# Full-height contraction for the tail block in the packed path's aggregation matmuls, with its padding, clears and ordering

A Trainium2 kernel in raw Bass, reviewed for correctness before it was run.

## The reference

~~~python
import numpy as np
import jax
import jax.numpy as jnp
def _softmax(x, axis=-1):
    return jax.nn.softmax(x, axis=axis)
def _gelu(x):
    return jax.nn.gelu(x, approximate=True)
def _silu(x):
    return jax.nn.silu(x)
def _sigmoid(x):
    return jax.nn.sigmoid(x)
def _layernorm(x, axis=-1, eps=1e-05):
    m = jnp.mean(x, axis=axis, keepdims=True)
    v = jnp.var(x, axis=axis, keepdims=True)
    return (x - m) / jnp.sqrt(v + eps)
def _scatter_add(tgt, idx, src, axis=0):
    return tgt.at[idx].add(src)
def _segment_sum(src, seg, n):
    return jax.ops.segment_sum(src, seg, n)
kernel_name = 'mk_adj_resnorm_d2_adj_r2_7188f0'
def setup_inputs(seed: int=0):
    np.random.seed(seed)
    _w = jnp.asarray
    def _rec_inputs():
        import jax
        import jax.numpy as jnp
        _gk = jax.random.key(seed)
        x = -0.0002037 + 1 * jax.random.normal(jax.random.fold_in(_gk, 1), (5000, 128), jnp.float32)
        _a = jax.random.bernoulli(jax.random.fold_in(_gk, 2), 0.0032, (5000, 5000))
        _a = jnp.logical_or(_a, jnp.swapaxes(_a, -1, -2))
        _a = jnp.logical_or(_a, jnp.eye(5000, dtype=bool))
        _af = _a.astype(jnp.float32)
        adj = _af
        return (x, adj)
    x, adj = _rec_inputs()
    def _L0_gnn_setup():
        import jax, jax.numpy as jnp
        import numpy as np
        N = 5000
        F = 128
        C = 16
        AL = 0.1
        EPS = 1e-12
        key = jax.random.key(seed)
        k1, k2, k3, k4 = jax.random.split(key, 4)
        A = (jax.random.uniform(k1, (N, N)) > 0.99).astype(jnp.float32)
        x = jax.random.normal(k2, (N, F), dtype=jnp.float32)
        h0 = jax.random.normal(k3, (N, F), dtype=jnp.float32)
        labels = jax.random.randint(k4, (N,), 0, C)
        y = jax.nn.one_hot(labels, C, dtype=jnp.float32)
        return {'input': x, 'A': A, 'h0': h0, 'y': y}
    _L0_gnn_all = _L0_gnn_setup()
    _L0_gnn_in = {k: v for k, v in _L0_gnn_all.items() if k in ('h0', 'y')}
    del _L0_gnn_all
    def _L1_gnn_setup():
        import jax, jax.numpy as jnp
        import numpy as np
        N = 3072
        HID = 128
        T = 350
        DENSITY = 0.05
        key = jax.random.key(seed)
        k1, k2, k3, k4, k5, k6 = jax.random.split(key, 6)
        h = jax.random.normal(k1, (N, HID), dtype=jnp.float32)
        a = jax.random.uniform(k2, (N, N), dtype=jnp.float32)
        mask = jax.random.uniform(k3, (N, N)) < DENSITY
        adj = jnp.where(mask, a, 0.0)
        simlar = jax.random.normal(k4, (N, N), dtype=jnp.float32)
        s = 1.0 / np.sqrt(HID)
        W_proj = jax.random.uniform(k5, (HID, HID), minval=-s, maxval=s, dtype=jnp.float32)
        b_proj = jnp.zeros((HID,), dtype=jnp.float32)
        W_gcn = jax.random.uniform(k6, (HID, HID), minval=-s, maxval=s, dtype=jnp.float32)
        b_gcn = jnp.zeros((HID,), dtype=jnp.float32)
        return {'h': h, 'adj': adj, 'simlar': simlar, 'W_proj': W_proj, 'b_proj': b_proj, 'W_gcn': W_gcn, 'b_gcn': b_gcn}
    _L1_gnn_all = _L1_gnn_setup()
    _L1_gnn_in = {k: v for k, v in _L1_gnn_all.items() if k in ('W_proj', 'b_proj', 'W_gcn', 'b_gcn')}
    del _L1_gnn_all
    return {'x': x, 'adj': adj, 'L0_gnn_h0': _L0_gnn_in['h0'], 'L0_gnn_y': _L0_gnn_in['y'], 'L1_gnn_W_proj': _L1_gnn_in['W_proj'], 'L1_gnn_b_proj': _L1_gnn_in['b_proj'], 'L1_gnn_W_gcn': _L1_gnn_in['W_gcn'], 'L1_gnn_b_gcn': _L1_gnn_in['b_gcn']}
def reference(x, adj, L0_gnn_h0, L0_gnn_y, L1_gnn_W_proj, L1_gnn_b_proj, L1_gnn_W_gcn, L1_gnn_b_gcn):
    import jax
    import jax.numpy as jnp
    def _L0_gnn_ref(input, A, h0, y):
        import jax, jax.numpy as jnp
        import numpy as np
        N = 5000
        F = 128
        C = 16
        AL = 0.1
        EPS = 1e-12
        adj = A * (y @ y.T)
        row_l1 = jnp.maximum(jnp.sum(jnp.abs(adj), axis=1, keepdims=True), EPS)
        adj = adj / row_l1
        support = adj @ input
        return (1.0 - AL) * support + AL * h0
    def _L1_gnn_ref(h, adj, simlar, W_proj, b_proj, W_gcn, b_gcn):
        import jax, jax.numpy as jnp
        import numpy as np
        N = 3072
        HID = 128
        T = 350
        DENSITY = 0.05
        sim = jnp.tanh(adj * simlar)
        filt = sim * (adj > 0).astype(sim.dtype)
        vals, idx = jax.lax.top_k(filt, T)
        nnz = jnp.sum(filt != 0, axis=1)
        keep = jnp.arange(T)[None, :] < nnz[:, None]
        rows = jnp.arange(filt.shape[0])[:, None]
        new_adj = jnp.zeros_like(filt).at[rows, idx].set(jnp.where(keep, vals, 0.0))
        h2 = jnp.tanh(h @ W_proj + b_proj)
        feat = jax.nn.relu(new_adj @ (h2 @ W_gcn) + b_gcn)
        return feat
    x = _layernorm(x + _L0_gnn_ref(x, adj, L0_gnn_h0, L0_gnn_y), axis=-1)
    x = _layernorm(x + _L1_gnn_ref(x, adj, adj, L1_gnn_W_proj, L1_gnn_b_proj, L1_gnn_W_gcn, L1_gnn_b_gcn), axis=-1)
    return x
_drawn_inputs = setup_inputs
def setup_inputs(seed=0):
    import zlib
    import numpy as np
    out = dict(_drawn_inputs(seed))
    spreads = {'L1_gnn_b_proj': (0.0, 0.1), 'L1_gnn_b_gcn': (0.0, 0.1)}
    factors = {}
    for name, (base, spread) in spreads.items():
        noise = np.random.default_rng([zlib.crc32(name.encode()), seed]).standard_normal(out[name].shape)
        drawn = base * np.exp(spread * noise) if base else spread * noise
        out[name] = jnp.asarray(drawn.astype(out[name].dtype))
    for name, factor in factors.items():
        out[name] = (out[name] * factor).astype(out[name].dtype)
    return out
~~~

## The kernel before

This version passed the check below.

Parts that the change does not touch are left out, as marked.

~~~python
from contextlib import ExitStack
import concourse.bass as bass
from concourse import mybir
P = 128
GROUP = 4
TOPK = 350
ALPHA = 0.1
L1_EPS = 1e-12
LN_EPS = 1e-5
TOP_BIT = 29
PER_BIT = 5
STEPS0 = 8
STEPS1 = 14 + PER_BIT * (TOP_BIT + 1)
ALU = mybir.AluOpType
ACT = mybir.ActivationFunctionType
F32 = mybir.dt.float32
BF16 = mybir.dt.bfloat16
I32 = mybir.dt.int32
F16 = mybir.dt.float16
U16 = mybir.dt.uint16
F8 = mybir.dt.float8e4
AX = mybir.AxisListType
BITS = 16
HALF_BITS = BITS // 2
ONE_BIT = 6
ONE_PAIR = (1 << ONE_BIT) * 0x0101
LOW = 2048.0
HUGE = 2.0 ** 63
PART_MAX = 32768.0
def packed_path(nc, x, adj, h0, y, w_proj, b_proj, w_gcn, b_gcn, out, flag):
    N, F = x.shape
    C = y.shape[1]
    FULL = N // P
    TAIL = N - FULL * P
    NB = FULL + 1
    LAST = NB - 1
    WORDS = P // BITS
    HB = (NB + 1) // 2
    HALF = [slice(0, HB * P), slice(HB * P, N)]
    PARTS = 2 * F + 2
    CHECKS = 11
    EARLY = NB - 4
    CUT = (EARLY // 12, EARLY // 5, EARLY * 4 // 7)
    LAG = 7
    assert F == P and 0 < TAIL <= 2 * WORDS and C == BITS and FULL % 2 == 1 and FULL > LAG
    assert NB * WORDS <= 512 and NB % 4 == 0
    def block(t):
        return LAST if isinstance(t, int) and t == 0 else t - 1
    def rows_in(b):
        return TAIL if isinstance(b, int) and b == LAST else P
    def rows_of(t):
        return rows_in(block(t))
    def at(a, b, m):
        if isinstance(b, int):
# ... lines 55 to 75 left out
    with ExitStack() as ctx:
        def sb(name, shape, dt=F32):
            return ctx.enter_context(nc.sbuf_tensor(name, shape, dt))
        def ps(name, shape, dt=F32):
            return ctx.enter_context(nc.psum_tensor(name, shape, dt))
        def sem(name):
            return ctx.enter_context(nc.semaphore(name))
        ident = sb("ident", [P, P])
        ident_b = sb("ident_b", [P, P], BF16)
        pack = sb("pack", [P, WORDS], BF16)
        ones = sb("ones", [P, P])
        consts = sb("consts", [P, 7])
# ... lines 88 to 96 left out
        x_parts = sb("x_parts", [P, NB, PARTS], F16)
        f_parts = sb("f_parts", [P, NB, PARTS], F16)
        a_words = sb("a_words", [P, NB, NB * WORDS], U16)
        g_words = sb("g_words", [P, NB, NB * WORDS], U16)
        setup = f_parts[:, :, :].rearrange("p b f -> p (b f)").bitcast(BF16)
        y2_t = setup[0:2 * C, 0:N]
        y2 = setup[:, N:N + NB * 2 * C].rearrange("p (b c) -> p b c", b=NB)
        y_halves = setup[:, N + NB * 2 * C:N + 2 * NB * 2 * C].rearrange("p (b c) -> p b c", b=NB)
        y_packed = sb("y_packed", [2 * C, NB * WORDS], BF16)
        a_rows = [[sb(f"a_rows{p}{h}", [P, HB * P]) for h in range(2)] for p in range(2)]
        LANES = P // 2
        turned_more = a_rows[0][0][:, 0:HB * P // 2].bitcast(U16).rearrange("p (b i) -> p b i", b=NB)
        a_bits = [sb(f"a_bits{h}", [P, HB * P], BF16) for h in range(2)]
        count_out = sb("count_out", [P, HB * P], BF16)
        turned = sb("turned", [P, 2, NB, LANES], U16)
        x_work = sb("x_work", [P, NB // 2 * F])
        even_odd = sb("even_odd", [P, 3])
        x_rest = x_work[:, :]
        X_HALF = (slice(0, NB // 2), slice(NB // 2, NB))
        same_class = sb("same_class", [P, NB * WORDS], U16)
        h0_rows = [sb(f"h0_rows{p}", [P, F]) for p in range(2)]
        h0_part = sb("h0_part", [P, F])
        xh = [sb(f"xh{p}", [P, F]) for p in range(2)]
        z_high = sb("z_high", [P, F])
        low_feat = sb("low_feat", [P, F])
        feat = sb("feat", [P, F])
        z = [sb(f"z{p}", [P, F]) for p in range(2)]
        stats = sb("stats", [P, 6])
        rs = sb("rs", [P, 4])
        mean_var = [sb(f"mean_var{p}", [P, 2]) for p in range(2)]
        var_eps = sb("var_eps", [P, 1])
        rstd = [sb(f"rstd{p}", [P, 1]) for p in range(2)]
        xn = [sb(f"xn{p}", [P, F]) for p in range(2)]
        xn_t = sb("xn_t", [F, P])
        h2_t = sb("h2_t", [F, P])
        f_rest = sb("f_rest", [P, F])
        zeros_in = sb("zeros_in", [P, 2 * NB])
        degree = sb("degree", [P, NB])
        x_sums = sb("x_sums", [P, NB])
        f_sums = sb("f_sums", [P, NB])
        square_out = sb("square_out", [P, F], BF16)
        need = sb("need", [P, NB])
        chk = sb("chk", [P, NB])
        holds = sb("holds", [P, 6, NB])
        good = sb("good", [P, 1])
        words = [ps(f"words{p}", [P, 512]) for p in range(2)]
        acc = [ps(f"acc{p}", [P, 512]) for p in range(2)]
        xnt_acc = ps("xnt_acc", [P, 512])
        proj_acc = ps("proj_acc", [P, 512])
        feat_acc = ps("feat_acc", [P, 512])
        y_turned = [a[0:2 * C, 0:2 * P].bitcast(BF16) for a in (proj_acc, feat_acc)]
        gram = [acc[0], acc[1], xnt_acc, proj_acc]
        s_const = sem("s_const")
        s_in = {n: sem(f"s_in_{n}") for n in ("y", "yt", "x", "xt", "wp", "wg", "bp", "bg")}
        s_cleared = sem("s_cleared")
        s_y = sem("s_y")
        s_parity = sem("s_parity")
        s_yt = sem("s_yt")
        s_yt_sb = sem("s_yt_sb")
        s_yp = sem("s_yp")
        s_yp_sb = sem("s_yp_sb")
        s_gram = sem("s_gram")
        s_gram_act = sem("s_gram_act")
        s_gram_dve = sem("s_gram_dve")
        s_bias = sem("s_bias")
        s_bias_sb = sem("s_bias_sb")
        s_xhigh = sem("s_xhigh")
        s_xrest = sem("s_xrest")
        s_xlow = sem("s_xlow")
        s_rows = [[sem(f"s_rows{p}{h}") for h in range(2)] for p in range(2)]
        s_h0 = [sem(f"s_h0{p}") for p in range(2)]
        s_bits = sem("s_bits")
        s_counted = sem("s_counted")
        s_packed = sem("s_packed")
        s_words = sem("s_words")
        s_masked = sem("s_masked")
        s_unpacked = sem("s_unpacked")
        s_acc = sem("s_acc")
        s_zhigh = sem("s_zhigh")
        s_lowfeat = sem("s_lowfeat")
        s_measured = sem("s_measured")
        s_h0part = sem("s_h0part")
        s_vareps = sem("s_vareps")
        s_floor = sem("s_floor")
        s_inverse = sem("s_inverse")
        s_z = sem("s_z")
        s_bn = sem("s_bn")
        s_biased = sem("s_biased")
        s_tanh1 = sem("s_tanh1")
        s_half = sem("s_half")
        s_xh = sem("s_xh")
        s_stats = sem("s_stats")
        s_rstd = sem("s_rstd")
        s_xn = sem("s_xn")
        s_kept = sem("s_kept")
        s_xnt = sem("s_xnt")
        s_xnt_sb = sem("s_xnt_sb")
        s_proj = sem("s_proj")
        s_h2 = sem("s_h2")
        s_feat = sem("s_feat")
        s_high = sem("s_high")
        s_rest = sem("s_rest")
        s_flow = sem("s_flow")
        s_passed = sem("s_passed")
# ... lines 201 to 205 left out
        s_flag = sem("s_flag")
        def turned_at(n, par):
            return turned_more if isinstance(n, int) and n == NB + 2 else turned[:, par, :, :]
        def block_view(a):
            return a[0:FULL * P, :].rearrange("(b p) f -> p b f", p=P)
        GRAM = (range(NB // 2 + 4), range(NB // 2 + 4, NB))
        GRAM_DVE = [b for b in range(NB) if b < NB // 4 or b % 2 or b in GRAM[1][:4]]
        GRAM_ACT = [b for b in range(NB) if b not in GRAM_DVE]
# ... lines 214 to 216 left out
        def copy_gram(copy, eng, b):
            eng.wait_ge(s_gram, b + 1)
            k = rows_in(b)
            copy(g_words[0:k, :, b * WORDS:(b + 1) * WORDS],
                 gram[b % 4][0:k, 0:NB * WORDS].rearrange("p (i w) -> p i w", w=WORDS))\
                .then_inc(gram_copied(b)[0], 1)
        engines = ctx.enter_context(nc.Block())
        @engines.sync
        def _(sp):
# ... lines 226 to 240 left out
            sp.dma_start(y_nat[:, 0:FULL, :], block_view(y)).then_inc(s_in["y"], 16)
            sp.wait_ge(s_cleared, 1)
            sp.dma_start(y_nat[0:TAIL, FULL, :], y[FULL * P:N, :]).then_inc(s_in["yt"], 16)
            load_rows(0, 0, 0)
# ... lines 245 to 265 left out
        def _(pool):
# ... lines 267 to 276 left out
            for bit in range(BITS):
                pool.affine_select(out=pack[:, :], in_=pack[:, :], compare_op=ALU.not_equal,
                                   fill=float(1 << bit),
                                   base=-(bit % HALF_BITS * 2 * WORDS + bit // HALF_BITS), pattern=[[-2, WORDS]],
                                   channel_multiplier=1).then_inc(s_const, 1)
                pool.wait_ge(s_const, 11 + bit)
# ... lines 283 to 301 left out
            def step(t, par, pair):
                odd = (par + 1) % 2
                if valid(t - 7):
                    m = rows_of(t - 7)
                    pool.wait_ge(s_rest, t - 6)
                    pool.tensor_tensor(at_cols(f_parts, block(t - 7), m, F, 2 * F), f_rest[0:m, :],
                                       low_scale[0:m, :].to_broadcast([m, F]), ALU.mult)\
                        .then_inc(s_flow, 1)
# ... lines 310 to 327 left out
                                   low_scale.to_broadcast([P, NB // 2 * F]), ALU.mult).then_inc(s_xlow, 1)
            steps(pool, step, LAG)
            def step1(t, par, pair):
                if valid(t - 2):
                    inverse_std(t + (NB - 2), par, rows_of(t - 2))
            steps(pool, step1, 2)
        @engines.tensor
        def _(pe):
            pe.wait_ge(s_const, 10)
            pe.wait_ge(s_y, 1)
            for b in range(NB):
                if b >= 8 and b % 4 == 0:
                    pe.wait_ge(s_yt_sb, b // 4 - 1)
                m = rows_in(b)
                tr = pe.transpose(y_turned[b // 4 % 2][:, (b % 4) * P:(b % 4) * P + m], y2[0:m, b, :],
                                  ident_b[0:m, 0:m])
                if b % 4 == 3 or b == LAST:
                    tr.then_inc(s_yt, 1)
            pe.wait_ge(s_const, 10 + BITS)
            pe.wait_ge(s_y, 2)
            for b in range(NB):
                mm = pe.matmul(xnt_acc[0:2 * C, b * WORDS:(b + 1) * WORDS], y_halves[:, b, :],
                               pack[:, :], start=True, stop=True)
            mm.then_inc(s_yp, 1)
            pe.wait_ge(s_yp_sb, 1)
            def gram_words(part):
                for b in part:
                    if b >= 4:
                        pe.wait_ge(*gram_copied(b - 4))
                    k = rows_in(b)
                    pe.matmul(gram[b % 4][0:k, 0:NB * WORDS], y2_t[:, b * P:b * P + k], y_packed[:, :],
                              start=True, stop=True).then_inc(s_gram, 1)
            def pack_rows(t, par, m, h):
                pe.wait_ge(s_bits, t * 2 + h + 1)
                if h == 0 and (not isinstance(t, int) or t >= 2):
                    pe.wait_ge(s_words, t - 1)
                for b in range(h * HB, HB if h == 0 else NB):
                    k = rows_in(b)
                    c = b * P - HALF[h].start
                    mm = pe.matmul(words[par][0:k, b * WORDS:(b + 1) * WORDS],
                                   a_bits[h][0:m, c:c + k], pack[0:m, :], start=True, stop=True)
                mm.then_inc(s_packed, 1)
            def multiply_ready(n, par):
                pe.wait_ge(s_unpacked, n + 1)
                if not isinstance(n, int) or n >= 2:
                    pe.wait_ge(s_z, n - 1)
            def multiply_blocks(n, par, m, parts, blocks, first=False, last=False):
                for b in blocks:
                    k = rows_in(b)
                    mm = pe.matmul(acc[par][0:m, 0:PARTS],
                                   turned_at(n, par)[0:k, b, :].bitcast(F8)[:, 0:m], parts[0:k, b, :],
                                   start=first and b == blocks[0], stop=last and b == blocks[-1])
                if last:
                    mm.then_inc(s_acc, 1)
            def multiply(n, par, m, parts, h):
                if h == 0:
                    multiply_ready(n, par)
                    if isinstance(n, int) and n == 0:
                        pe.wait_ge(s_xlow, 2)
                        pe.wait_ge(s_gram_act, len(GRAM_ACT))
                        pe.wait_ge(s_gram_dve, len(GRAM_DVE))
                multiply_blocks(n, par, m, parts, range(h * HB, HB if h == 0 else NB), h == 0, h == 1)
            def early(t, lo, hi):
                if lo == 0:
                    multiply_ready(t + NB, t)
                    pe.wait_ge(s_cleared, 3)
                    pe.wait_ge(s_flow, EARLY)
                multiply_blocks(t + NB, t, rows_of(t), f_parts, [block(u) for u in range(lo, hi)], lo == 0)
            def step(t, par, pair):
                odd = (par + 1) % 2
                if valid(t):
                    pack_rows(t, par, rows_of(t), 0)
                if valid(t - 5):
                    m5 = rows_of(t - 5)
                    pe.wait_ge(s_xn, t - 4)
                    pe.transpose(xnt_acc[:, 0:m5], xn[odd][0:m5, :], ident[0:m5, 0:m5]).then_inc(s_xnt, 1)
                if valid(t - 2):
                    multiply(t - 2, par, rows_of(t - 2), x_parts, 0)
                if valid(t - 6):
                    m6 = rows_of(t - 6)
                    pe.wait_ge(s_in["wg"], 16)
                    pe.wait_ge(s_bias_sb, 1)
                    pe.wait_ge(s_h2, t - 5)
                    if not isinstance(t, int) or t >= 7:
                        pe.wait_ge(s_rest, t - 6)
                    pe.matmul(feat_acc[0:m6, 0:F], h2_t[:, 0:m6], wg[:, :], start=True, stop=True)\
                        .then_inc(s_feat, 1)
                if isinstance(t, int) and t == NB + 4:
                    early(1, 0, CUT[0])
                if isinstance(t, int) and t == LAST:
                    multiply(t - 2, par, rows_of(t - 2), x_parts, 1)
                if valid(t):
                    pack_rows(t, par, rows_of(t), 1)
                if valid(t - 5):
                    pe.wait_ge(s_in["wp"], 16)
                    pe.wait_ge(s_xnt_sb, t - 4)
                    if not isinstance(t, int) or t >= 6:
                        pe.wait_ge(s_h2, t - 5)
                    pe.matmul(proj_acc[:, 0:m5], wp[:, :], xn_t[:, 0:m5], start=True, stop=True)\
                        .then_inc(s_proj, 1)
                if valid(t - 2) and not (isinstance(t, int) and t == LAST):
                    multiply(t - 2, par, rows_of(t - 2), x_parts, 1)
                if isinstance(t, int) and t == NB + 2:
                    early(0, 0, EARLY // 2)
                if isinstance(t, int) and t == NB + 3:
                    early(0, EARLY // 2, EARLY)
                if isinstance(t, int) and t == NB + 4:
                    early(1, CUT[0], CUT[1])
                if isinstance(t, int) and t == NB + 5:
                    early(1, CUT[1], CUT[2])
            def bias():
# ... lines 439 to 443 left out
            def step1(t, par, pair):
                if isinstance(t, int) and t < 2:
                    if t == 1:
                        early(1, CUT[2], EARLY)
                    multiply_blocks(t + NB, par, rows_of(t), f_parts,
                                    [block(u) for u in range(EARLY, NB)], last=True)
                    return
                for h in range(2):
                    multiply(t + NB, par, rows_of(t), f_parts, h)
            steps(pe, step1, 0)
            pe.wait_ge(s_good, CHECKS)
# ... lines 455 to 457 left out
        def _(act):
            act.wait_ge(s_const, 8)
            act.activation(tanh1, ones[:, 0:1], ACT.Tanh).then_inc(s_tanh1, 1)
            act.wait_ge(s_cleared, 2)
            def gram_copies(part):
                for b in part:
# ... lines 464 to 469 left out
                gram_copies(GRAM[0])
            def count_zeros(t, par, pair, h, m):
                act.wait_ge(s_rows[par][h], pair * 16 + 16)
                w = HALF[h].stop - HALF[h].start
                col = zeros_in[0:m, bass.ds(t * 2 + h, 1)]
                act.wait_ge(s_counted, t * 2 + h)
                act.activation(count_out[0:m, 0:w], a_rows[par][h][0:m, 0:w], ACT.Relu,
                               bias=ones[0:m, 0:1], scale=-HUGE,
                               accum_out=col).then_inc(s_counted, 1)
            def measure(parts, sums, t, n):
                m = rows_of(t)
                if not isinstance(n, int) or n >= 1:
                    act.wait_ge(s_measured, n)
                if isinstance(n, int) and n == 0:
                    act.wait_ge(s_xhigh, 1)
                act.activation(square_out[0:m, :], at_cols(parts, block(t), m, 0, F), ACT.Square,
                               scale=1.0 / PART_MAX, accum_out=sums[0:m, bass.ds(t, 1)])\
                    .then_inc(s_measured, 1)
            def step(t, par, pair):
                odd = (par + 1) % 2
                if valid(t - 1):
                    act.wait_ge(s_packed, t * 2)
                    act.activation(at(a_words, block(t - 1), P), words[odd][:, 0:NB * WORDS], ACT.Copy)\
                        .then_inc(s_words, 1)
                if valid(t - 6):
                    m6 = rows_of(t - 6)
                    act.wait_ge(s_in["bp"], 16)
                    act.wait_ge(s_proj, t - 5)
                    if not isinstance(t, int) or t >= 7:
                        act.wait_ge(s_feat, t - 6)
                    act.activation(h2_t[:, 0:m6], proj_acc[:, 0:m6], ACT.Tanh, bias=bp_col[:, :])\
                        .then_inc(s_h2, 1)
                if valid(t):
                    count_zeros(t, par, pair, 0, rows_of(t))
                if valid(t - 5):
                    m5 = rows_of(t - 5)
                    act.wait_ge(s_xnt, t - 4)
                    if not isinstance(t, int) or t >= 6:
                        act.wait_ge(s_proj, t - 5)
                    act.activation(xn_t[:, 0:m5], xnt_acc[:, 0:m5], ACT.Copy).then_inc(s_xnt_sb, 1)
                if valid(t):
                    count_zeros(t, par, pair, 1, rows_of(t))
                if valid(t - 1):
                    measure(x_parts, x_sums, t - 1, t - 1)
                if valid(t - 6):
                    act.wait_ge(s_feat, t - 5)
                    act.activation(at_cols(f_parts, block(t - 6), m6, 0, F), feat_acc[0:m6, 0:F], ACT.Copy)\
                        .then_inc(s_high, 1)
            steps(act, step, LAG, {0: high_parts, 1: lambda: gram_copies(GRAM[1])})
            act.wait_ge(s_high, NB)
            steps(act, lambda t, par, pair: measure(f_parts, f_sums, t, t + NB), 0)
        @engines.vector
        def _(dve):
            dve.memset(y_nat[:, FULL, :], 0.0)
            dve.memset(xs[:, FULL, :], 0.0).then_inc(s_cleared, 1)
            for p in range(2):
                dve.memset(words[p][:, LAST * WORDS:NB * WORDS], 0.0)
            dve.memset(g_words[:, :, LAST * WORDS:NB * WORDS], 0)
            dve.memset(zeros_in[:, :], N / 2)
            for a in (degree, x_sums, f_sums):
                dve.memset(a[:, :], 0.0)
            dve.memset(x_parts[:, :, 2 * F], 1.0)
            dve.memset(x_parts[:, :, 2 * F + 1], LOW)
            dve.memset(a_words[:, :, LAST * WORDS:NB * WORDS], 0).then_inc(s_cleared, 1)
            dve.wait_ge(s_in["y"], 16)
            dve.wait_ge(s_in["yt"], 16)
            dve.wait_ge(s_cleared, 2)
            dve.tensor_copy(y2[:, :, 0:C], y_nat[:, :, :])
            dve.tensor_copy(y2[:, :, C:2 * C], y_nat[:, :, :]).then_inc(s_y, 1)
            dve.wait_ge(s_const, 10 + BITS)
            dve.tensor_reduce(even_odd[:, 2:3], pack[:, :], AX.X, ALU.add).then_inc(s_parity, 1)
            dve.wait_ge(s_parity, 1)
            dve.tensor_scalar(even_odd[:, 0:1], even_odd[:, 2:3], float(1 << HALF_BITS), None,
                              ALU.is_lt).then_inc(s_parity, 1)
            dve.tensor_scalar(even_odd[:, 1:2], even_odd[:, 2:3], float(1 << HALF_BITS), None,
                              ALU.is_ge).then_inc(s_parity, 1)
            dve.wait_ge(s_parity, 3)
            dve.tensor_scalar(y_halves[:, :, 0:C], y_nat[:, :, :], even_odd[:, 0:1], None, ALU.mult)
            dve.tensor_scalar(y_halves[:, :, C:2 * C], y_nat[:, :, :], even_odd[:, 1:2], None,
                              ALU.mult).then_inc(s_y, 1)
            for g in range(-(-NB // 4)):
                dve.wait_ge(s_yt, g + 1)
                w = min((g + 1) * 4 * P, N) - g * 4 * P
                dve.tensor_copy(y2_t[:, g * 4 * P:g * 4 * P + w],
                                y_turned[g % 2][:, 0:w]).then_inc(s_yt_sb, 1)
            dve.wait_ge(s_yp, 1)
            dve.tensor_copy(y_packed[:, :], xnt_acc[0:2 * C, 0:NB * WORDS]).then_inc(s_yp_sb, 1)
            def gram_copies(part):
                for b in part:
                    if b in GRAM_DVE:
                        copy_gram(dve.tensor_copy, dve, b)
            def bias():
                dve.wait_ge(s_bias, 1)
                dve.tensor_copy(bg_all[:, :], feat_acc[:, 0:F]).then_inc(s_bias_sb, 1)
            def feature_ones():
                dve.memset(f_parts[:, :, 2 * F], 1.0)
                dve.memset(f_parts[:, :, 2 * F + 1], LOW).then_inc(s_cleared, 1)
            k = [0]
            def done(ins):
                k[0] += 1
                ins.then_inc(s_good, 1)
                dve.wait_ge(s_good, k[0])
            def check_y_sums():
                done(dve.tensor_reduce(chk[:, :], y_nat[:, :, :], AX.X, ALU.add))
                done(dve.tensor_scalar(holds[:, 1, :], chk[:, :], 1.0, None, ALU.is_le))
            def check_y():
                y_flat = y_nat[:, :, :].rearrange("p b c -> p (b c)")
                done(dve.scalar_tensor_tensor(y_flat, y_flat, 1.0, y_flat, ALU.is_equal, ALU.is_equal))
                done(dve.tensor_reduce(holds[:, 2, :], y_nat[:, :, :], AX.X, ALU.min))
            def check_sums():
                dve.wait_ge(s_measured, 2 * NB)
                done(dve.tensor_scalar(holds[:, 3, :], x_sums[:, :], 1.0, None, ALU.is_le))
                done(dve.tensor_scalar(holds[:, 4, :], f_sums[:, :], 1.0, None, ALU.is_le))
                dve.wait_ge(s_counted, 2 * NB)
                zeros_in_2 = zeros_in[:, :].rearrange("p (b h) -> p b h", h=2)
                done(dve.tensor_tensor(chk[:, :], zeros_in_2[:, :, 0], zeros_in_2[:, :, 1], ALU.add))
                done(dve.tensor_scalar(need[:, :], chk[:, :], -1.0, float(N), ALU.mult, ALU.add))
                done(dve.tensor_scalar(holds[:, 5, :], need[:, :], float(TOPK), None, ALU.is_le))
                assert k[0] == CHECKS - 2
            def unpack(n, par, m, source, lo, hi):
                if isinstance(n, int) and n == 1 and lo == 0:
                    dve.wait_ge(s_xlow, 2)
                if isinstance(n, int) and n == NB + 2:
                    if lo == 0:
                        dve.wait_ge(s_bits, 2 * NB)
                        dve.wait_ge(s_counted, 2 * NB)
                elif lo == 0 and (not isinstance(n, int) or n >= 2):
                    dve.wait_ge(s_acc, n - 1)
                last = HALF_BITS if m == P else 1
                for bit in range(lo // 2, min(hi // 2, last)):
                    shift = ONE_BIT - bit
                    op = ALU.logical_shift_left if shift >= 0 else ALU.logical_shift_right
                    up = dve.tensor_scalar(
                        turned_at(n, par)[:, :, bit * WORDS:(bit + 1) * WORDS],
                        source.rearrange("p (b w) -> p b w", w=WORDS),
                        abs(shift), ONE_PAIR, op, ALU.bitwise_and)
                    if bit == last - 1:
                        up.then_inc(s_unpacked, 1)
            def cast(t, par, pair, h):
                m = rows_of(t)
                w = HALF[h].stop - HALF[h].start
                dve.wait_ge(s_rows[par][h], pair * 16 + 16)
# ... lines 612 to 619 left out
            def step(t, par, pair):
# ... lines 621 to 623 left out
                if valid(t - 7):
# ... lines 625 to 628 left out
                    dve.tensor_tensor(f_rest[0:m7, :], feat_acc[0:m7, 0:F],
                                      at_cols(f_parts, block(t - 7), m7, 0, F),
                                      ALU.subtract).then_inc(s_rest, 1)
                def bits(lo, hi):
                    if valid(t - 1):
                        unpack(t - 1, odd, rows_of(t - 1), same_class[:, :], lo, hi)
                def begin(t_of, u, lo, hi):
                    if isinstance(t, int) and t == t_of:
                        unpack(u + NB, u % 2, rows_of(u), at(a_words, block(u), P), lo, hi)
                begin(NB + 3, 1, 0, BITS // 2)
                if valid(t - 1):
                    if isinstance(t, int) and t == 1:
                        cast(t, par, pair, 1)
                        gram_copies(GRAM[1])
# ... lines 643 to 645 left out
                    dve.wait_ge(s_unpacked, t - 1)
                    dve.tensor_tensor(same_class[:, :], at(a_words, block(t - 1), P),
                                      at(g_words, block(t - 1), P), ALU.bitwise_and).then_inc(s_masked, 1)
                if valid(t - 4):
# ... lines 650 to 675 left out
                if post:
# ... lines 677 to 679 left out
                    dve.scalar_tensor_tensor(z[odd][0:m, :], acc[odd][0:m, F:2 * F], rs[0:m, 3:4],
                                             z_high[0:m, :], ALU.mult, ALU.add).then_inc(s_z, 1)
                if valid(t) and not (isinstance(t, int) and t == 1):
                    cast(t, par, pair, 1)
                if post:
# ... lines 685 to 688 left out
                if post:
                    dve.wait_ge(s_bn, t - 2)
                    dve.sem_inc(s_passed, 1)
                    dve.bn_aggr(mean_var[odd][0:m, :], stats[0:m, :]).then_inc(s_stats, 1)
                bits(10, BITS)
# ... lines 694 to 704 left out
            def step1(t, par, pair):
                odd = (par + 1) % 2
                def bits(lo, hi):
                    if valid(t) and (not isinstance(t, int) or t > 2):
                        unpack(t + NB, par, rows_of(t), at(a_words, block(t), P), lo, hi)
                bits(0, 2)
                post = valid(t - 2)
# ... lines 712 to 739 left out
                if post:
                    dve.wait_ge(s_bn, t + (NB - 1))
                    dve.sem_inc(s_passed, 1)
                    dve.bn_aggr(mean_var[par][0:m, :], stats[0:m, :]).then_inc(s_stats, 1)
                bits(10, 14)
# ... lines 745 to 748 left out
                bits(14, BITS)
                if isinstance(t, int) and t == 1:
                    check_y()
                if isinstance(t, int) and t == NB - 1:
                    check_sums()
            steps(dve, step1, 3)
# ... lines 755 to 760 left out
def general_path(nc, x, adj, h0, y, w_proj, b_proj, w_gcn, b_gcn, out, flag):
    N, F = x.shape
    C = y.shape[1]
    FULL = N // P
    TAIL = N - FULL * P
    NB = FULL + 1
    NG = -(-NB // GROUP)
    assert F == P and 0 < TAIL <= 32
    def rows_of(b):
        return P if b < FULL else TAIL
# ... lines 771 to 774 left out
    with ExitStack() as ctx:
        def sb(name, shape, dt=F32):
            return ctx.enter_context(nc.sbuf_tensor(f"general_{name}", shape, dt))
        def ps(name, shape, dt=F32):
            return ctx.enter_context(nc.psum_tensor(f"general_{name}", shape, dt))
        def sem(name):
            return ctx.enter_context(nc.semaphore(f"general_{name}"))
# ... lines 782 to 848 left out
        def _(sp):
            bad = sp.value_load(flag[0:1, 0:1], min_val=0, max_val=1)
            with sp.If(bad != 0):
# ... lines 852 to 864 left out
                def store(t, m):
                    sp.wait_ge(s_result, t + 1)
                    sp.dma_start(out[row_range(t, m), :], result[0:m, :]).then_inc(s_out, 16)
                sp.sem_inc(s_out, 16)
                load(0, 0, P)
                with sp.Fori(1, FULL) as t:
# ... lines 871 to 999 left out
        def _(dve):
            bad = dve.value_load(flag[0:1, 0:1], min_val=0, max_val=1)
            with dve.If(bad != 0):
# ... lines 1003 to 1019 left out
                for i in range(2, 6):
                    dve.wait_ge(s_in[i], 16)
                dve.sem_inc(s_gram_free, 2)
                dve.sem_inc(s_copied, 2)
                def layer_norm(s, m, zin, zout):
                    done(dve.bn_stats(stats[0:m, 0:6], zin[0:m, :]))
                    dve.sem_inc(s_passed, 1)
                    done(dve.bn_aggr(col[0:m, 2:4], stats[0:m, 0:6]))
                    dve.tensor_scalar(col[0:m, 4:5], col[0:m, 3:4], LN_EPS, None, ALU.add)\
# ... lines 1029 to 1036 left out
                def layer0(t, m):
# ... lines 1038 to 1045 left out
                    dve.wait_ge(s_gram_free, t * NG + (NG + 2))
                    dve.sem_inc(s_weighted, 1)
                    dve.wait_ge(s_rowsum, t + 1)
                    done(dve.tensor_scalar(col[0:m, 1:2], col[0:m, 0:1], L1_EPS, None, ALU.max))
                    done(dve.reciprocal(col[0:m, 1:2], col[0:m, 1:2]))
                    done(dve.tensor_scalar(weights[0:m, :], weights[0:m, :], col[0:m, 1:2], None, ALU.mult))
                    dve.sem_inc(s_scaled, 1)
                    dve.sem_inc(s_rows_free, 1)
                    done(dve.scalar_tensor_tensor(z1[0:m, :], at(h0s, t, m), ALPHA, at(xs, t, m),
                                                  ALU.mult, ALU.add))
# ... lines 1056 to 1064 left out
                def layer1(t, m):
# ... lines 1066 to 1072 left out
                    done(dve.memset(bit, 1 << TOP_BIT))
                    dve.sem_inc(s_passed, 1)
                    start = base[0] + base[1]
                    with dve.Fori(0, TOP_BIT + 1) as i:
# ... lines 1077 to 1080 left out
                        done(dve.tensor_scalar(mask, n_ge, float(TOPK), None, ALU.is_ge))
                        dve.sem_inc(s_passed, 1)
                        done(dve.copy_predicated(thr.bitcast(I32), mask, cand))
                        done(dve.tensor_scalar(bit, bit, 1, None, ALU.logical_shift_right))
# ... lines 1085 to 1092 left out
                    done(dve.scalar_tensor_tensor(scratch[0:m, :], a_rows[0:m, :], need, scratch[0:m, :],
                                                  ALU.is_le, ALU.mult))
                    dve.sem_inc(s_rows_free, 1)
                    done(dve.scalar_tensor_tensor(scratch[0:m, :], weights[0:m, :], thr, scratch[0:m, :],
                                                  ALU.is_gt, ALU.add))
                    done(dve.tensor_tensor(weights[0:m, :], weights[0:m, :], scratch[0:m, :], ALU.mult))
                    dve.sem_inc(s_scaled, 1)
                    dve.wait_ge(s_support, t + (NB + 1))
                    done(dve.tensor_tensor(z1[0:m, :], support[0:m, :], bg_all[0:m, :], ALU.add))
# ... lines 1102 to 1104 left out
                    layer_norm(t + NB, m, z, result).then_inc(s_result, 1)
                    assert start is not None and base[1] == STEPS1 - 3 - PER_BIT * (TOP_BIT + 1)
                with dve.Fori(0, FULL) as t:
                    layer0(t, P)
# ... lines 1109 to 1112 left out
def gnn_kernel(nc, x, adj, h0, y, w_proj, b_proj, w_gcn, b_gcn, out):
    with nc.sbuf_tensor("flag", [1, 1], I32) as flag:
        packed_path(nc, x, adj, h0, y, w_proj, b_proj, w_gcn, b_gcn, out, flag)
        general_path(nc, x, adj, h0, y, w_proj, b_proj, w_gcn, b_gcn, out, flag)
_INS = ['x', 'adj', 'L0_gnn_h0', 'L0_gnn_y', 'L1_gnn_W_proj', 'L1_gnn_b_proj', 'L1_gnn_W_gcn', 'L1_gnn_b_gcn']
def kernel(**inputs):
# ... lines 1119 to 1124 left out
    for name in _INS:
        a = _np.ascontiguousarray(inputs[name])
        arrays[f"in_{name}_dram"] = a
        args.append(nc.dram_tensor(f"in_{name}_dram", a.shape, _mybir.dt.from_np(a.dtype), kind="ExternalInput").ap())
    shape = inputs['x'].shape
    args.append(nc.dram_tensor("out_0_dram", shape, _mybir.dt.from_np(_np.dtype('float32')), kind="ExternalOutput").ap())
# ... lines 1131 to 1134 left out
~~~

## The change

The aggregation matmuls now contract over all 128 partitions for every column block, so the 8-row tail block has the same shape as the others. The padding rows must contribute zero: the adjacency words are already zero there, and `feature_ones` now clears the tail block of `f_parts` so that the moving operand is finite. ScalarE waits for that clear before it writes the first feature rows. The clear of `a_words` shrinks to the tail block, and a `s_ready` increment on TensorE follows the waits that open each multiply.

~~~diff
--- before.py
+++ after.py
@@ -150,8 +150,9 @@
         s_in = {n: sem(f"s_in_{n}") for n in ("y", "yt", "x", "xt", "wp", "wg", "bp", "bg")}
         s_cleared = sem("s_cleared")
         s_y = sem("s_y")
         s_parity = sem("s_parity")
+        s_ready = sem("s_ready")
         s_yt = sem("s_yt")
         s_yt_sb = sem("s_yt_sb")
         s_yp = sem("s_yp")
         s_yp_sb = sem("s_yp_sb")
@@ -370,13 +371,13 @@
             def multiply_ready(n, par):
                 pe.wait_ge(s_unpacked, n + 1)
                 if not isinstance(n, int) or n >= 2:
                     pe.wait_ge(s_z, n - 1)
+                pe.sem_inc(s_ready, 1)
             def multiply_blocks(n, par, m, parts, blocks, first=False, last=False):
                 for b in blocks:
-                    k = rows_in(b)
                     mm = pe.matmul(acc[par][0:m, 0:PARTS],
-                                   turned_at(n, par)[0:k, b, :].bitcast(F8)[:, 0:m], parts[0:k, b, :],
+                                   turned_at(n, par)[:, b, :].bitcast(F8)[:, 0:m], parts[:, b, :],
                                    start=first and b == blocks[0], stop=last and b == blocks[-1])
                 if last:
                     mm.then_inc(s_acc, 1)
             def multiply(n, par, m, parts, h):
@@ -512,8 +513,10 @@
                 if valid(t - 1):
                     measure(x_parts, x_sums, t - 1, t - 1)
                 if valid(t - 6):
                     act.wait_ge(s_feat, t - 5)
+                    if isinstance(t, int) and t == 6:
+                        act.wait_ge(s_cleared, 3)
                     act.activation(at_cols(f_parts, block(t - 6), m6, 0, F), feat_acc[0:m6, 0:F], ACT.Copy)\
                         .then_inc(s_high, 1)
             steps(act, step, LAG, {0: high_parts, 1: lambda: gram_copies(GRAM[1])})
             act.wait_ge(s_high, NB)
@@ -529,9 +532,9 @@
             for a in (degree, x_sums, f_sums):
                 dve.memset(a[:, :], 0.0)
             dve.memset(x_parts[:, :, 2 * F], 1.0)
             dve.memset(x_parts[:, :, 2 * F + 1], LOW)
-            dve.memset(a_words[:, :, LAST * WORDS:NB * WORDS], 0).then_inc(s_cleared, 1)
+            dve.memset(a_words[:, LAST, LAST * WORDS:NB * WORDS], 0).then_inc(s_cleared, 1)
             dve.wait_ge(s_in["y"], 16)
             dve.wait_ge(s_in["yt"], 16)
             dve.wait_ge(s_cleared, 2)
             dve.tensor_copy(y2[:, :, 0:C], y_nat[:, :, :])
@@ -561,8 +564,9 @@
             def bias():
                 dve.wait_ge(s_bias, 1)
                 dve.tensor_copy(bg_all[:, :], feat_acc[:, 0:F]).then_inc(s_bias_sb, 1)
             def feature_ones():
+                dve.memset(f_parts[:, LAST, :], 0.0)
                 dve.memset(f_parts[:, :, 2 * F], 1.0)
                 dve.memset(f_parts[:, :, 2 * F + 1], LOW).then_inc(s_cleared, 1)
             k = [0]
             def done(ins):
~~~

## The check

The check is the build for the chip, then a run in the instruction-level simulator with its race detector on. The run must end, and the outputs must be finite and agree with the reference within bounds. The ways it can end:

A. it passes
B. a data race: two accesses to the same memory (SBUF, PSUM or DRAM) that nothing orders, a PSUM bank conflict among them
C. a semaphore race: a wait that different increments can meet, or an increment or clear that is not ordered with a wait and can change what the wait sees
D. deadlock or hang: instructions wait on each other for ever, whether the build finds the cycle, the simulator stops, or the run times out
E. NaN or inf turns up in an output or on the way
F. wrong values: finite, but they differ from the reference by more than the check allows
G. a read of memory that was never written or still holds another tile's data, or an access out of bounds
H. the build refuses the kernel: no space, an operand or instruction that the hardware rules do not allow, or a check of the builder such as low-precision accumulation
I. the chip stops the program with an error

## The review, before the run

Sizes: N = 5000, FULL = 39, TAIL = 8, NB = 40, LAST = 39, WORDS = 8, F = 128, PARTS = 258.

**Stationary operand, rows 8..127 of block LAST.**
- `unpack` writes `turned_at(n, par)[:, :, ...]` on all partitions.
- Its sources, `same_class` and `at(a_words, ..., P)`, are full height.
- `words[p][:, LAST * WORDS:NB * WORDS]` is cleared once. The pack matmul writes only `[0:k]` there, and the Trainium skill's PSUM page says data on inactive partitions stays untouched.
- ScalarE copies all 128 rows, so the padding words are zero. `g_words` is cleared in the same columns. Safe.
- For a tail row block only bit 0 is unpacked: 8 uint16 lanes, or 16 fp8 columns. The matmul reads `[:, 0:8]`. Safe.
- `turned_more` holds 2560 uint16, which is 40 × 64. Safe.

**Smaller `a_words` clear.** The ScalarE copy rewrites every `a_words` block over `0:NB * WORDS`, so the other blocks do not need the memset. The memset still carries the second `s_cleared` increment.

**Moving operand, `x_parts`.** `xs[:, FULL, :]` is zeroed before the tail load. The low-part write uses `[P, NB // 2 * F]`, and the two ones columns are set on all partitions. TensorE waits for `s_xlow` 2. The high-part code is not shown, but a full-height `xs` clear implies a full-height copy. No NaN expected.

**Moving operand, `f_parts`.** The setup aliases end at element 7560 and block LAST starts at 39 · 258 = 10062. Columns 0..255 of its padding rows were therefore never written before, and the new memset is needed. `early` waits `s_cleared` 3 before any read.

**Cross-engine order of the new clear.**
- ScalarE's first `f_parts` write, at t = 6, now waits `s_cleared` 3.
- GpSimd's low write at t = 7 waits `s_rest` 1, which VectorE raises after reading ScalarE's output.
- t = 6 is a Python int, because `block(t - 7)` needs an int t at 7.
- The call site of `feature_ones` is not shown. If VectorE reaches it before its step 7, nothing cycles. The natural place is beside `gram_copies(GRAM[1])` at t = 1.

**`s_ready`.** Only TensorE increments it, nothing waits on it, and it reaches about 80. It is harmless.

**Least trusted: inside `feature_ones`.** Three VectorE instructions run with nothing between them:
- `dve.memset(f_parts[:, LAST, :], 0.0)` writes columns 0..257 of block LAST, including 256 and 257.
- `dve.memset(f_parts[:, :, 2 * F], 1.0)` writes column 256 of every block, LAST included.
- `dve.memset(f_parts[:, :, 2 * F + 1], LOW)` writes column 257 likewise.

The first overlaps each of the other two in one element per partition. It has no `then_inc`, and no VectorE wait follows it. Only the third raises `s_cleared`, which orders later readers but not these writes among themselves.

The existing code shows how strictly same-engine hazards are treated:
- `count_out` is never read, yet ScalarE waits for its own `s_counted` before rewriting it.
- `square_out` is also never read, yet it is guarded by `s_measured`. These two waits can only serve write-after-write.
- `dve.wait_ge(s_unpacked, t - 1)` guards a VectorE write-after-read on `same_class`.
- The unsynchronised VectorE neighbours that are shown, such as the two halves of `y2`, the columns of `even_odd`, the unpack lanes and the old pair of ones memsets, touch disjoint bytes.

The Trainium skill's VectorE page also says the drain between operations is not a data-visibility fence. A detector that demands these waits should report the overlapping memsets. Clearing only `f_parts[:, LAST, 0:2 * F]`, or waiting on a semaphore after the first memset, would close it.

If the detector trusts in-order writes on one engine, the values are right: ones and LOW land last, and padding products are 0 × finite.

**Numerics.** Unchanged apart from added zero products.

A 0.29, B 0.58, C 0.02, D 0.04, E 0.01, F 0.02, G 0.02, H 0.01, I 0.01
Forecast: B

## The result

The version failed with a data race.

~~~text
RaceCondition: Single-core race (core 0)
WRITE(f_parts) without proper synchronization with prior op WRITE(f_parts) which is DVE instruction #64, but this WRITE is only synchronized with DVE instructions through #62.
Prior Instruction I-2791 : DVE Memset out=[dt.uint32@f_parts_set+5031:[[5160, 128], [1, 129]]] mode=Const constant=0 
Current Instruction I-2792 : DVE Memset out=[dt.float16@f_parts_set+256:[[10320, 128], [258, 40]]] mode=Const constant=15360 
~~~

## The repair

A later version passed the same check. Against the failing version:

~~~diff
--- before.py
+++ after.py
@@ -559,19 +559,19 @@
             dve.tensor_copy(y_packed[:, :], xnt_acc[0:2 * C, 0:NB * WORDS]).then_inc(s_yp_sb, 1)
             def gram_copies(part):
                 for b in part:
                     if b in GRAM_DVE:
                         copy_gram(dve.tensor_copy, dve, b)
             def bias():
                 dve.wait_ge(s_bias, 1)
                 dve.tensor_copy(bg_all[:, :], feat_acc[:, 0:F]).then_inc(s_bias_sb, 1)
             def feature_ones():
-                dve.memset(f_parts[:, LAST, :], 0.0)
+                dve.memset(f_parts[:, LAST, 0:2 * F], 0.0)
                 dve.memset(f_parts[:, :, 2 * F], 1.0)
                 dve.memset(f_parts[:, :, 2 * F + 1], LOW).then_inc(s_cleared, 1)
             k = [0]
             def done(ins):
                 k[0] += 1
                 ins.then_inc(s_good, 1)
                 dve.wait_ge(s_good, k[0])
             def check_y_sums():
                 done(dve.tensor_reduce(chk[:, :], y_nat[:, :, :], AX.X, ALU.add))
~~~

## Why

**The fault.** It lies in three consecutive VectorE instructions in `feature_ones`:

- `dve.memset(f_parts[:, LAST, :], 0.0)`, which the change added
- `dve.memset(f_parts[:, :, 2 * F], 1.0)`
- `dve.memset(f_parts[:, :, 2 * F + 1], LOW).then_inc(s_cleared, 1)`

The first covers the whole tail block, columns 0 to 257. The second writes column 256 of every block, the tail block included. The added memset carries no `then_inc`, and no VectorE wait stands between it and the next. Two writes to the same bytes are therefore ordered by nothing that the detector accepts.

**The message, in numbers.** A partition's row of `f_parts` holds 40 · 258 = 10320 fp16 elements, the partition step printed for the current instruction.

The prior instruction is printed as uint32, so its row is 5160 words. It starts at word 5031, which is fp16 element 10062 = 39 · 258, the start of block LAST. It runs for 129 words, or 258 elements: the whole block.

The current instruction starts at element 256 and takes 40 steps of 258. Its constant 15360 is 0x3C00, which is 1.0 in fp16. Its last element is 256 + 39 · 258 = 10318. That element lies in word 5159, which is 5031 + 128, the last word of the clear.

So the two memsets meet in exactly one element per partition. The message says that the second is synchronised with VectorE only through #62, while the clear is #64.

The `LOW` memset overlaps the clear at element 10319 in the same way. The run stopped at the first pair, so this second conflict was not reported.

**Why the old pair passed.** Columns 256 and 257 are different bytes, so the two original memsets never overlapped. The added clear introduced the overlap.

**The repair.** Its one changed line is `dve.memset(f_parts[:, LAST, 0:2 * F], 0.0)`. It clears elements 10062 to 10317, so both column memsets are now disjoint from it. No wait among the three is needed any longer.

This is a cure. The overlap is gone, and every column of the tail block is still written on all partitions: 0 to 255 by the clear, 256 and 257 by the column memsets. `s_cleared` is still raised by the last memset, so the waits for `s_cleared` 3 in `early` and in the ScalarE step keep their meaning.

**What has nothing to do with it.** The repair leaves the rest of the change as it was, and the later version passed. So the `s_ready` increment, the smaller `a_words` clear, the matmuls over all partitions and the new ScalarE wait did not cause this failure, and they do not fail the check.

**Not settled.** A wait on a semaphore raised by the clear, placed before the second memset, should satisfy the detector too; this was not run. The failing run stopped at the race, so it does not show whether its final values would have been right.

## On a chip

No evidence shown settles it. The Trainium skill's VectorE page reports stale reads between consecutive Vector instructions without a semaphore, but it measures no pair of overlapping writes. If the zero did land last, column 256 or 257 would be 0 in the tail block's 8 real rows and the sums taken through those columns would be wrong.

## The review in hindsight

The forecast was right, and the review named the cause: "The first overlaps each of the other two in one element per partition. It has no `then_inc`, and no VectorE wait follows it."

Two steps decided it. The first was to list the column range of each memset in `feature_ones`, rather than accept that the ones are simply written after the zeros. The second was to learn the detector's rule from code that had already passed. The waits on `s_counted` before `count_out` and on `s_measured` before `square_out` protect outputs that nothing in the printed code reads, while the unsynchronised VectorE neighbours that are shown touch disjoint bytes.

One of the two cures it offered, clearing only `f_parts[:, LAST, 0:2 * F]`, is the repair that passed. It also cleared the `s_ready` increment, the smaller `a_words` clear and the padding rows, and the repaired version keeps all of these.

## What to carry to other kernels

When a clear is added in front of existing initialising writes in a kernel with hand-written semaphores, work out the element range of each write. In the failing run the detector rejected two memsets of one engine that shared one element per partition, although they stood in program order. Make the ranges disjoint, as the repair did, before reaching for another semaphore. Check too that the narrowed clear and its neighbours together still cover every byte that is read later.
